# A change to a kernel

A Trainium2 kernel in raw Bass. Each change is traced through the code before it is run; then its result is given, and at the end why.

## The inputs

The reference program's inputs, by name, type and shape:

~~~text
x: float32 [4, 1024, 512]
ctx_1024: float32 [4, 1024, 512]
L0_xattn_Wq: float32 [512, 512]
L0_xattn_Wk: float32 [512, 512]
L0_xattn_Wv: float32 [512, 512]
L0_xattn_bv: float32 [512]
L0_xattn_Wo: float32 [512, 512]
L0_xattn_bo: float32 [512]
L0_ffn_controller: float32 [512, 32, 4]
L0_ffn_f1: float32 [512, 32, 4, 32]
L0_ffn_bias: float32 [32, 4, 32]
L0_ffn_f2: float32 [32, 4, 32, 512]
~~~

## The kernel

This version passes the check below. Parts that the changes do not touch are left out, as marked.

~~~python
from contextlib import ExitStack
import concourse.bass as bass
from concourse import mybir
F32 = mybir.dt.float32
F32R = mybir.dt.float32r
BF16 = mybir.dt.bfloat16
ALU = mybir.AluOpType
ACT = mybir.ActivationFunctionType
AX = mybir.AxisListType
P = 128
B, S, D = 4, 1024, 512
H, HD = 16, 32
HG = 4
NG = H // HG
T = B * S
CH = 512
NCH = T // CH
KD = D // P
TT = CH // P
E, ES = 32, 4
NE = E * ES
F = 32
GT = E
NGR = T // GT
E4 = NE // 4
# ... lines 26 to 31 stand in the diff
    m = Plan()
    m.q_hi = nc.dram_tensor("q_hi", (NG, P, T), F32).ap()
# ... lines 34 to 39 stand in the diff
    m.x2 = nc.dram_tensor("x_mid", (T, D), F32).ap()
    m.xn = nc.dram_tensor("x_mid_norm", (T, D), F32).ap()
# ... lines 42 to 173 stand in the diff
                body(0, True, False)
                with act.Fori(1, NCH - 1) as c:
                    body(c, False, False)
                body(NCH - 1, False, True)
            @block.vector
            def _(dve):
# ... lines 180 to 249 stand in the diff
                with dve.Fori(1, NCH - 1) as c:
                    body(c, False, False)
# ... lines 252 to 303 stand in the diff
    STEPS = [(0, 0), (0, 3), (0, 1), (0, 2)] + [(1, j) for j in (4, 0, 5, 1, 6, 2, 7, 3)]
    NS = len(STEPS)
    SPAN = [(max(CH * sh, P * j), CH * (sh + 1) - max(CH * sh, P * j)) for sh, j in STEPS]
    TOGETHER = [CH // w if w <= CH // 2 else 1 for _, w in SPAN]
    UNITS = [HG // n for n in TOGETHER]
    UNIT0 = [sum(UNITS[:k]) for k in range(NS + 1)]
    DIAG = [k for k, (sh, j) in enumerate(STEPS) if P * j >= CH * sh]
    CHUNKS = [(h, i, 0, (i + 1) * P, True) for h in range(HG) for i in range(ST // 2)]
    EARLY = len(CHUNKS)
    for h in range(HG):
        for i in range(ST // 2, ST):
            CHUNKS.append((h, i, 0, CH, False))
            CHUNKS.append((h, i, CH, (i + 1) * P - CH, True))
    NC = len(CHUNKS)
    TRIED = [sum(c[3] for c in CHUNKS[:n] if c[4]) for n in range(NC + 1)]
    SINGLE = 3
    GROUPS = [[[k] for k in range(NS)] if it < SINGLE else [[k, k + 1] for k in range(0, NS, 2)] for it in range(NIT)]
    LEFT = [21, 12, 5] + [0] * (NIT - 3)
    TURN_LATE = [3, 3, 2] + [0] * (NIT - 3)
    PROLOGUE = NC - LEFT[0]
    SLOTS_P = 4
    MASK0 = {k: sum(UNITS[i] for i in DIAG[:n]) for n, k in enumerate(DIAG)}
    MASKS = sum(UNITS[k] for k in DIAG)
    FULL = [k for k, (sh, j) in enumerate(STEPS) if P * j < CH * sh]
# ... lines 328 to 332 left out
    TURN_SLOT = 2
# ... lines 334 to 340 left out
    def plan():
        length = [3.44 * SPAN[k][1] / CH + 0.4 + 4 * max(0.12, SPAN[(k + 1) % NS][1] / 2400) for k in range(NS)]
        takes, turn_early = [], []
        for it in range(NIT):
            long = [sum(length[k] for k in group) if it < SINGLE else 1.0 for group in GROUPS[it]]
            last, stop = len(long) - 1, TURN_LATE[it]
# ... lines 347 to 353 left out
            room = [sum(long[stop:i + 1]) / sum(long[stop:]) for i in range(len(long))]
# ... lines 355 to 364 left out
    TAKES, TURN_EARLY = plan()
    BEFORE, total = {}, PROLOGUE
    for it in range(NIT):
        for g in range(len(GROUPS[it])):
            BEFORE[it, g] = total
            total += TAKES[it][g]
    RINGS = {}
    with ExitStack() as ctx:
        def sb(name, shape, dt):
# ... lines 374 to 388 stand in the diff
        mx_l = sb("mx_l", [P, HG * ST // 2], F32)
        m_row = [sb(f"m_row{i}", [HG * ST // 2, P], F32R) for i in range(2)]
        o_sb = sb("o_sb", [P, 2, CH], F32)
        d_sb = sb("d_sb", [P, 2, CH], F32)
        d_t = sb("d_t", [P, 2, NB, 32], F32)
        r_t = sb("r_t", [P, 2, NB], F32)
        r_sb = sb("r_sb", [P, 2, CH], F32)
        o_n = sb("o_n", [P, 2, CH], F32)
# ... lines 397 to 408 stand in the diff
        joined = sem("joined")
        step_done = sem("step_done")
        values_done = sem("values_done")
        mx_filled = sem("mx_filled")
        mx_read = sem("mx_read")
# ... lines 414 to 420 left out
        spread = sem("spread")
# ... lines 422 to 435 left out
        for it in range(NIT):
            for g in range(len(GROUPS[it])):
                first = sum(portions(TAKES[it][g], 2 * HG)[:TURN_SLOT])
                if it < SINGLE and g == TURN_LATE[it]:
                    place("turn", 2 * it + 1)
                if g == TURN_EARLY[it]:
                    place("turn", 2 * it + 2)
                for n in range(TAKES[it][g]):
                    if n == first and it >= SINGLE and g == TURN_LATE[it]:
                        place("turn", 2 * it + 1)
# ... lines 446 to 481 stand in the diff
                                 o_n[:, half]).then_inc(o_stored[half], 16)
                def place_row(turn):
                    it, late = turn // 2, turn % 2
                    sp.wait_ge(m_row_ready, turn + 1)
                    sp.dma_start(qs[it % SLOTS][R:R + 1, late].rearrange("p h s -> p (h s)").bitcast(F32),
                                 m_row[late][:].bitcast(F32)).then_inc(m_placed, 16)
                place_row(0)
                load(sp, 1)
                for it in range(NIT):
                    place_row(2 * it + 1)
                    if it > 0:
                        store(it - 1, 1)
                    if it >= SINGLE and it + 1 < NIT:
# ... lines 495 to 500 stand in the diff
                    store(it, 0)
                store(NIT - 1, 1)
                for half in range(2):
                    sp.wait_ge(o_stored[half], 16 * NIT)
            @block.gpsimd
            def _(pool):
                for i in range(SLOTS):
                    pool.memset(ks[i][R:R + 1].bitcast(F32), 1.0).then_inc(row_ready, 1)
                pool.wait_ge(row_ready, SLOTS)
                pool.wait_ge(const_in, 48)
                def mask(it, k):
                    e0, m = ident[:, 0:1], TOGETHER[k]
                    for u in range(UNITS[k]):
                        pool.wait_ge(exp_done, it * UNIT0[NS] + UNIT0[k] + u + 1)
                        if STEPS[k][1] == 0:
                            pool.tensor_tensor(pt[:, k % SLOTS_P, u, 0:1], e0, e0, ALU.mult)
                            part = pt[:, k % SLOTS_P, u, 1:P]
                            pool.affine_select(part, part, [[1, P - 1]], ALU.is_ge, 0.0, base=0,
                                               channel_multiplier=-1).then_inc(masked, 1)
                        else:
                            part = pt[:, k % SLOTS_P, u * m:(u + 1) * m, 0:P]
                            pool.affine_select(part, part, [[0, m], [1, P]], ALU.is_ge, 0.0, base=-1,
                                               channel_multiplier=-1).then_inc(masked, 1)
                def join(it, n):
                    if n == 1 and it > 0:
                        pool.wait_ge(step_done, it * NS)
                    for h in range(HG):
                        pool.wait_ge(exp_done, it * UNIT0[NS] + UNIT0[FULL[n]] + h + 1)
                        if n > 1:
                            pool.wait_ge(joined, (it * JOINS + n - 2) * HG + h + 1)
                        first = pt[:, FULL[0] % SLOTS_P, h] if n == 1 else p_sum[:, h]
                        pool.tensor_tensor(p_sum[:, h], first, pt[:, FULL[n] % SLOTS_P, h], ALU.add).then_inc(joined, 1)
                def divide(it, half):
                    pool.wait_ge(spread, it * 2 + half + 1)
                    pool.wait_ge(o_read, (it * 2 + half) * 2 + 2)
                    if it > 0:
                        pool.wait_ge(o_stored[half], it * 16)
                    pool.tensor_tensor(o_n[:, half], o_sb[:, half], r_sb[:, half], ALU.mult).then_inc(divided, 1)
                for it in range(NIT):
                    for k in DIAG:
                        mask(it, k)
                        if k in (4, 8):
                            half = 1 if k == 4 else 0
# ... lines 544 to 549 left out
            def _(dve):
                dve.memset(ones[:], 1.0).then_inc(const_ready, 1)
                dve.memset(ban[:, 0:CH - P], 0.0).then_inc(const_ready, 1)
                dve.wait_ge(const_in, 48)
                dve.wait_ge(const_ready, 2)
                def invert(it, half):
                    n = it * 2 + half
                    dve.wait_ge(o_read, n * 2 + 2)
                    dve.transpose(d_t[:, half].rearrange("p b c -> p (b c)"), d_sb[:, half]).then_inc(d_turned, 1)
                    dve.wait_ge(d_turned, n + 1)
                    dve.reciprocal(r_t[:, half], d_t[:, half, :, 0]).then_inc(inverted, 1)
# ... lines 561 to 563 left out
                    dve.transpose(r_sb[:, half], r_t[:, half].unsqueeze(2).broadcast_to([P, NB, 32])
                                  ).then_inc(spread, 1)
                def maximum(n):
# ... lines 567 to 576 left out
                    if diag:
                        dve.tensor_tensor_reduce(tried[:, TRIED[c]:TRIED[c] + w], got, ban0[:] if i == 0 else ban[:, CH - w:CH],
                                                 1.0, -3e38, ALU.add, ALU.max, to[:, col:col + 1]).then_inc(mx_read, 1)
# ... lines 580 to 588 left out
                for it in range(NIT):
                    for g in range(len(GROUPS[it])):
                        if g in inversions(it):
                            half = inversions(it)[g]
# ... lines 593 to 598 left out
            def _(act):
                def negate(turn):
                    it, late = turn // 2, turn % 2
# ... lines 602 to 747 left out
def route(nc, a, m, keep):
    NT = T // P
    GQ = P // GT
    CHAIN = 7
    XR = 3
    MID, END = 2, 3
    with ExitStack() as ctx:
        def sb(name, shape, dt):
            return ctx.enter_context(nc.sbuf_tensor(name, shape, dt))
        def sem(name):
            return ctx.enter_context(nc.semaphore(name))
# ... lines 759 to 763 left out
        ident = sb("ident3", [P, P], F32)
# ... lines 765 to 770 left out
        xn = sb("xn3", [P, XR, D], F32)
        xn_t = sb("xn_t", [P, 2, KD, P], F32)
        stats = sb("stats3", [P, 6], F32)
        mv = sb("mv3", [P, 2], F32)
        ve = sb("ve3", [P, 1], F32)
        half = sb("half_ve3", [P, 1], F32)
        sd = sb("sd3", [P, 1], F32)
        r0 = sb("r03", [P, 1], F32)
        r1 = sb("r13", [P, 1], F32)
        rstd = sb("rstd3", [P, 1], F32)
        best = sb("best", [P, GQ], F32)
        pick_t = sb("pick_t", [P, XR, P], F32)
        bank = ctx.enter_context(nc.psum_tensor("p3_bank", [P, 8, 512], F32))
        A, TB, LB, DB = 0, 2, 4, 6
        const_in = sem("c3_in")
# ... lines 786 to 796 left out
        chain = sem("chain3")
        sd_done = sem("sd3_done")
        xn_done = sem("xn3_done")
        turned = sem("turned")
# ... lines 801 to 924 left out
                def link(i, n, ins):
                    ins.then_inc(chain, 1)
                    dve.wait_ge(chain, i * CHAIN + n)
# ... lines 928 to 959 left out
                def moments(i):
                    dve.wait_ge(chain, i * CHAIN + 1)
                    dve.bn_aggr(mv[:], stats[:]).then_inc(chain, 1)
# ... lines 963 to 1034 left out
def experts(nc, a, m, kept):
    NT = T // P
    GQ = P // GT
    TS = 4
    SETS = NT // TS
    EQ = 4
    NQ = E4 // EQ
    UT = 4
    XR, SR = 3, 4
    HALVES = 2
    DH = D // HALVES
    UNITS = B * HALVES
    CHUNKS = DH // P
# ... lines 1048 to 1051 left out
    RING = 3
    ONCE = 32
    SUM = 2 * RING
    SUMS = [(h * CHUNKS + ch, b * 2 + w) for b in range(B) for h in range(HALVES) for ch in range(CHUNKS) for w in range(2)]
    with ExitStack() as ctx:
        def sb(name, shape, dt):
            return ctx.enter_context(nc.sbuf_tensor(name, shape, dt))
        def sem(name):
            return ctx.enter_context(nc.semaphore(name))
# ... lines 1061 to 1065 left out
        bank = ctx.enter_context(nc.psum_tensor("p4_bank", [P, 8, 512], F32))
# ... lines 1067 to 1075 left out
        hi_done = sem("xd_hi_done")
        lo_done = sem("xd_lo_done")
# ... lines 1078 to 1084 left out
        x_in = [sem(f"x4_in{i}") for i in range(XR)]
# ... lines 1086 to 1089 left out
        turned = sem("y_turned")
# ... lines 1091 to 1099 left out
        with nc.Block() as block:
# ... lines 1101 to 1167 left out
            def _(act):
# ... lines 1169 to 1176 left out
                def activate(n):
                    act.wait_ge(inner_done, (KD - 1) * NQ + n + 1)
                    part = inner[:, n * EQ:(n + 1) * EQ]
# ... lines 1180 to 1215 left out
            def _(dve):
                def add_up(k, n):
                    part = inner[:, n * EQ:(n + 1) * EQ]
                    got = bank[:, n].rearrange("p (e g) -> p e g", e=EQ)
                    dve.wait_ge(hidden, k * NQ + n + 1)
                    if k == 0:
                        dve.tensor_tensor(part, got, bias[:, n * EQ:(n + 1) * EQ].unsqueeze(2).broadcast_to([P, EQ, NGR]),
                                          ALU.add).then_inc(inner_done, 1)
                    else:
                        dve.wait_ge(inner_done, (k - 1) * NQ + n + 1)
                        dve.tensor_tensor(part, got, part, ALU.add).then_inc(inner_done, 1)
                def turn(u, ch):
# ... lines 1228 to 1233 left out
                    ins.then_inc(turned, 1)
# ... lines 1235 to 1246 left out
            def _(pe):
                def gather(k, n):
                    if k > 0:
                        pe.wait_ge(lo_done, (k - 1) * SETS + n + 1)
# ... lines 1251 to 1255 left out
                    for t in range(TS):
                        i = n * TS + t
                        for x in (x_hi, x_lo):
                            for g in range(GQ):
                                part = slice(g * GT, (g + 1) * GT)
                                mm = pe.matmul(bank[:, n % 2 * GQ + g, t * NE:(t + 1) * NE], x[part, i], pick_tok[part, i],
                                               start=x is x_hi, stop=x is x_lo, tile_position=(g * GT, 0))
                    mm.then_inc(gathered, 1)
                def layer_one(k):
# ... lines 1265 to 1268 left out
                    for n in range(NQ):
                        for e in range(EQ):
                            for q in range(4):
                                es = e * IDX + n // 2 * 8 + q // 2 * 4 + n % 2 * 2 + q % 2
                                mm = pe.matmul(bank[q * F:(q + 1) * F, n, e * NGR:(e + 1) * NGR],
                                               f1[:, k % 2, es * F:(es + 1) * F], disp[:, es], start=True, stop=True,
                                               tile_position=(0, q * F), skip_group_check=True)
                        mm.then_inc(hidden, 1)
                def make(u, pair):
# ... lines 1278 to 1284 left out
                    else:
                        pe.wait_ge(inner_done, (KD - 1) * NQ + n * 2 + 2)
                    for i in range(2):
                        for q in range(qp * 2, qp * 2 + 2):
                            part = slice(q * F, (q + 1) * F)
                            for c in range(4):
                                e = (mp * 2 + i) * 4 + c
                                mm = pe.matmul(bank[c * GT:(c + 1) * GT, n % RING * 2 + q % 2, i * DH:(i + 1) * DH],
                                               inner[part, e, b * GT:(b + 1) * GT], f2[e // PIECE][part, e % PIECE, h * DH:(h + 1) * DH],
                                               start=True, stop=True, tile_position=(q * F, c * GT), skip_group_check=True)
                    mm.then_inc(made, 1)
                def combine(u, ch):
                    for w in range(2):
                        v = (u * CHUNKS + ch) * 2 + w
                        if v == 0:
                            pe.wait_ge(pick_in, 16 * 4)
                            pe.wait_ge(inner_done, KD * NQ)
                        if w == 0:
                            pe.wait_ge(turned, u * CHUNKS + ch + 1)
                        if v >= 2:
                            pe.wait_ge(sum_kept, v - 1)
                        for n in range(UT):
                            i = SUMS[v][1] * UT + n
                            for g in range(GQ):
                                mm = pe.matmul(bank[g * GT:(g + 1) * GT, SUM + v % 2, n * P:(n + 1) * P],
                                               pick[:, i, g * GT:(g + 1) * GT], y_rows[ch][:, ((w * UT + n) * GQ + g) // 2, :, g % 2],
                                               start=True, stop=True, tile_position=(0, g * GT))
                        mm.then_inc(summed, 1)
# ... lines 1313 to 1318 left out
                for u in range(UNITS):
                    for pair in range(PAIRS):
                        if u + 1 < UNITS:
                            make(u + 1, pair)
                        if pair == 1 and u > 0:
                            combine(u - 1, 1)
                        if pair == 4:
# ... lines 1326 to 1333 stand in the diff
        keep = Plan()
        keep.inner = sb("inner", [P, E4, NGR], F32)
        keep.pick_at = nc.sbuf_base
        keep.pick_tok = sb("pick_tok", [P, T // P, NE], F32R)
        keep.x_hi_at = nc.sbuf_base
        keep.x_hi = sb("x_hi", [P, T // P, P], F32R)
        keep.x_lo_at = nc.sbuf_base
        keep.x_lo = sb("x_lo", [P, T // P, P], F32R)
        keep.f1_at = nc.sbuf_base
# ... lines 1343 to 1345 left out
        keep.raw_in = ctx.enter_context(nc.semaphore("xn_raw_in"))
        route(nc, a, m, keep)
        experts(nc, a, m, keep)
def layout(**inputs):
    import numpy as np
    def arr(x):
        return np.ascontiguousarray(np.asarray(x))
    i = inputs
    ctx = arr(i["ctx_1024"])
    r = np.arange(P)
    ban = np.where(r[:, None] >= r[None, :], np.float32(MASKED), np.float32(0))
    ban0 = ban.copy()
    ban0[0, 0] = 0.0
# ... lines 1359 to 1364 stand in the diff
        "wo_t": arr(arr(i["L0_xattn_Wo"]).T),
        "bv": arr(i["L0_xattn_bv"]),
        "bo": arr(i["L0_xattn_bo"]),
        "controller": arr(i["L0_ffn_controller"]).reshape(D, NE),
        "f1": arr(i["L0_ffn_f1"]).reshape(D, NE * F),
        "bias_col": arr(arr(i["L0_ffn_bias"]).reshape(4, 4, 2, 2, 2, F).transpose(2, 4, 5, 1, 3, 0)).reshape(P, E4),
        "f2": arr(arr(i["L0_ffn_f2"]).reshape(4, 4, 2, 2, 2, F, D).transpose(2, 4, 5, 1, 3, 0, 6)).reshape(P, E4, D),
        "ident": np.eye(P, dtype=np.float32),
        "mask_st": arr(np.stack([ban.T, ban0.T])),
# ... lines 1374 to 1389 left out
~~~

## The check

Each version is built for the chip and then run in the instruction-level simulator with its race detector on. The run must end, and the outputs must be finite and agree with the reference within bounds. A version can fail by a data race, a semaphore race, a deadlock, NaN or inf, wrong values, a read of memory that it has not written, or a refusal by the build. The simulator fills memory that was never written with NaN and refuses most reads of bytes that still belong to an earlier tile.

## Change 1, to the kernel above

~~~diff
--- before.py
+++ after.py
@@ -26,6 +26,7 @@
 EPS = 1e-5
 SCALE = float(HD) ** -0.5
 MASKED = -1e30
+SLOTS = 3
 class Plan:
     pass
 def scratch(nc):
@@ -34,6 +35,7 @@
     m.q_lo = nc.dram_tensor("q_lo", (NG, P, T), F32).ap()
     m.k_hi = nc.dram_tensor("k_hi", (NG, P, T), F32).ap()
     m.k_lo = nc.dram_tensor("k_lo", (NG, P, T), F32).ap()
+    m.mean_rstd = nc.dram_tensor("mean_rstd_rows", (NCH, 2, CH), F32).ap()
     m.v = nc.dram_tensor("v_rows", (T, D), F32).ap()
     m.o = nc.dram_tensor("o_t", (NG, P, T), F32).ap()
     m.pick = nc.dram_tensor("pick_rows", (T // P, NE, P), F32).ap()
@@ -42,132 +44,214 @@
     return m
 def held(eng, value):
     return value if isinstance(value, int) else eng.snap(value)
-def project(nc, a, m):
+def room(nc, ctx):
+    def sb(name, shape, dt):
+        return ctx.enter_context(nc.sbuf_tensor(name, shape, dt))
+    def sem(name):
+        return ctx.enter_context(nc.semaphore(name))
+    r = Plan()
+    r.ks_at = -(-nc.sbuf_base // 64) * 64
+    r.ks = [sb(f"k_stack{i}", [P, HG, S], F32R) for i in range(SLOTS)]
+    r.qs_at = nc.sbuf_base
+    r.qs = [sb(f"q_stack{i}", [P, 2, HG, CH], F32R) for i in range(SLOTS)]
+    r.vt_at = nc.sbuf_base
+    r.vt = [sb(f"v_tile{i}", [P, S // P, P], F32) for i in range(SLOTS)]
+    r.pt = sb("p_t", [P, 4, HG, CH], F32)
+    r.p_sum = sb("p_sum", [P, HG, CH], F32)
+    r.ban_at = nc.sbuf_base
+    r.ban = sb("ban", [P, CH], F32)
+    r.ban0 = sb("ban0", [P, P], F32)
+    r.tried_at = nc.sbuf_base
+    r.tried = sb("tried", [P, HG * 2 * CH // P * (CH // P + 1) // 2 * P], BF16)
+    r.ident = sb("ident2", [P, P], F32)
+    r.rest_at = nc.sbuf_base
+    r.q_stored = sem("q_stored")
+    r.const_in = sem("const_in")
+    r.first_in = sem("first_in")
+    r.rest_in = sem("rest_in")
+    r.loaded = [sem(f"loaded{i}") for i in range(SLOTS)]
+    return r
+def fetch_q(eng, m, r, it, half, done):
+    b, g, slot = it // NG, it % NG, it % SLOTS
+    for n, part in enumerate((m.q_hi, m.q_hi, m.q_lo)):
+        src = part.rearrange("g (h p) (b s) -> b g p h s", p=HD, b=B)[b, g, :, :, half * CH:(half + 1) * CH]
+        eng.dma_start(r.qs[slot][n * HD:(n + 1) * HD, half].bitcast(F32), src).then_inc(done, 16)
+def fetch_k(eng, m, r, it, cols, done):
+    b, g, slot = it // NG, it % NG, it % SLOTS
+    for n, part in enumerate((m.k_hi, m.k_lo, m.k_hi)):
+        src = part.rearrange("g (h p) (b s) -> b g p h s", p=HD, b=B)[b, g, :, :, cols]
+        eng.dma_start(r.ks[slot][n * HD:(n + 1) * HD, :, cols].bitcast(F32), src).then_inc(done, 16)
+def fetch_v(eng, m, r, it):
+    src = m.v.rearrange("(b t p) (g n) -> b g p t n", b=B, p=P, g=NG)[it // NG, it % NG]
+    eng.dma_start(r.vt[it % SLOTS][:], src).then_inc(r.loaded[it % SLOTS], 16)
+def project(nc, a, m, r):
     with ExitStack() as ctx:
-        def sb(name, shape, dt):
-            return ctx.enter_context(nc.sbuf_tensor(name, shape, dt))
+        def at(name, shape, dt, offset):
+            return nc.alloc_sbuf_tensor_at(name, shape, dt, offset=offset)
         def sem(name):
             return ctx.enter_context(nc.semaphore(name))
-        w_raw = sb("w_raw", [P, 3, KD, D], F32)
-        w_hi = sb("w_hi", [P, 3, KD, D], F32R)
-        w_lo = sb("w_lo", [P, 3, KD, D], F32R)
-        bv_row = sb("bv_row", [P, D], F32)
-        ident = sb("ident", [P, P], F32)
-        x_in = sb("x_in", [P, TT, D], F32)
-        xn = sb("xn", [P, TT, D], F32)
-        c_in = sb("c_in", [P, KD, CH], F32)
-        c_hi = sb("c_hi", [P, KD, CH], F32R)
-        c_lo = sb("c_lo", [P, KD, CH], F32R)
-        t_hi = sb("t_hi", [P, KD, CH], F32R)
-        t_lo = sb("t_lo", [P, KD, CH], F32R)
-        k_hi = sb("k_hi_s", [P, NG, CH], F32R)
-        k_lo = sb("k_lo_s", [P, NG, CH], F32R)
-        q_hi = sb("q_hi_s", [P, NG, CH], F32R)
-        q_lo = sb("q_lo_s", [P, NG, CH], F32R)
-        v_out = sb("v_out", [P, TT, D], F32)
-        stats = sb("stats", [P, TT, 6], F32)
-        mv = sb("mv", [P, TT, 2], F32)
-        ve = sb("ve", [P, TT], F32)
-        sd = sb("sd", [P, TT], F32)
-        r0 = sb("r0", [P, TT], F32)
-        r1 = sb("r1", [P, TT], F32)
-        r2 = sb("r2", [P, TT], F32)
-        rstd = sb("rstd", [P, TT], F32)
-        gate = sb("gate", [P, 1], F32)
+        TILE = KD * CH * 4
+        w_raw = at("w_raw", [P, 3, KD, D], F32, r.ks_at)
+        w_hi = at("w_hi", [P, 3, KD, D], F32R, r.qs_at - 3 * TILE)
+        x_in = at("x_in", [P, TT, D], F32, r.qs_at)
+        c_in = at("c_in", [P, KD, CH], F32, r.qs_at + TILE)
+        x_t = at("x_t", [P, KD, CH], F32, r.qs_at + 2 * TILE)
+        bv_row = at("bv_row", [P, D], F32, r.qs_at + 3 * TILE)
+        q_hi = at("q_hi_s", [P, NG, CH], F32R, r.qs_at + 4 * TILE)
+        q_lo = at("q_lo_s", [P, NG, CH], F32R, r.qs_at + 5 * TILE)
+        spread = at("mean_rstd", [P, 2, CH], F32, r.vt_at)
+        late = r.vt_at + 2 * CH * 4
+        t_hi = at("t_hi", [P, KD, CH], F32R, late)
+        t_lo = at("t_lo", [P, KD, CH], F32R, late + TILE)
+        c_hi = at("c_hi", [P, KD, CH], F32R, late + 2 * TILE)
+        c_lo = at("c_lo", [P, KD, CH], F32R, late + 3 * TILE)
+        k_hi = at("k_hi_s", [P, NG, CH], F32R, late + 4 * TILE)
+        k_lo = at("k_lo_s", [P, NG, CH], F32R, late + 5 * TILE)
+        v_out = at("v_out", [P, TT, D], F32, r.tried_at)
+        small = r.tried_at + TILE
+        stats = at("stats", [P, TT, 6], F32, small)
+        mv = at("mv", [P, TT, 2], F32, small + 128)
+        ve = at("ve", [P, TT], F32, small + 192)
+        sd = at("sd", [P, TT], F32, small + 224)
+        r0 = at("r0", [P, TT], F32, small + 256)
+        r1 = at("r1", [P, TT], F32, small + 288)
+        r2 = at("r2", [P, TT], F32, small + 320)
+        gate = at("gate", [P, 1], F32, small + 352)
+        w_lo = at("w_lo", [P, 3, KD, D], F32R, r.rest_at)
         bank = ctx.enter_context(nc.psum_tensor("p1_bank", [P, 8, 512], F32))
-        W_ORDER = (1, 2, 0)
-        consts_in = sem("consts_in")
-        w_in = [sem(f"w_in{i}") for i in range(3)]
+        piece_in = [sem(f"piece_in{k}") for k in range(KD)]
+        piece_hi = sem("piece_hi")
+        piece_lo = sem("piece_lo")
+        bv_in = sem("bv_in")
+        w_in = [sem("wq_in"), None, sem("wv_in")]
         w_hi_done = sem("w_hi_done")
         w_lo_done = sem("w_lo_done")
         x_loaded = sem("x_loaded")
+        x_t_loaded = sem("x_t_loaded")
         c_loaded = sem("c_loaded")
         c_hi_done = sem("c_hi_done")
         c_lo_done = sem("c_lo_done")
         chain = sem("chain")
         sd_ready = sem("sd_ready")
-        xn_ready = sem("xn_ready")
+        spread_out = sem("spread_out")
+        spread_in = sem("spread_in")
+        less_mean = sem("less_mean")
+        x_t_ready = sem("x_t_ready")
+        t_hi_done = sem("t_hi_done")
+        t_lo_done = sem("t_lo_done")
         filled = sem("filled")
         hi_done = sem("hi_done")
         lo_done = sem("lo_done")
         k_stored = sem("k_stored")
-        q_stored = sem("q_stored")
         v_stored = sem("v_stored")
+        q_stored = r.q_stored
         xr = a.x.rearrange("b s d -> (b s) d").rearrange("(c t p) d -> c p t d", t=TT, p=P)
+        xt = a.x_t.rearrange("c (k p) s -> c p k s", p=P)
         cr = a.ctx_t.rearrange("c (k p) s -> c p k s", p=P)
+        wr = [w.rearrange("(k p) n -> p k n", p=P) for w in (a.wq_t, a.wk_t, a.wv_t)]
         vr = m.v.rearrange("(c t p) d -> c p t d", t=TT, p=P)
+        row_out = m.mean_rstd.rearrange("c n (t p) -> c p t n", p=P)
         by_chunk = {n: x.rearrange("g p (c s) -> c p g s", c=NCH) for n, x in
                     (("k_hi", m.k_hi), ("k_lo", m.k_lo), ("q_hi", m.q_hi), ("q_lo", m.q_lo))}
-        GPC = 16
-        APC = 12
+        GPC = 12
+        APC = 8
         CHAIN = 8
+        HALVES = [slice(0, KD // 2), slice(KD // 2, KD)]
         with nc.Block() as block:
             @block.sync
             def _(sp):
+                def mean_rstd(c, c_plus):
+                    sp.wait_ge(chain, held(sp, c * CHAIN + CHAIN))
+                    sp.dma_start(row_out[c], mv[:], allow_slow_non_contiguous=True).then_inc(spread_out, 16)
+                    sp.wait_ge(spread_out, held(sp, c_plus * 16))
+                    sp.dma_start(spread[:], m.mean_rstd[c].unsqueeze(0).broadcast_to([P, 2, CH])).then_inc(spread_in, 16)
+                for k in range(KD):
+                    sp.dma_start(c_in[:, k], cr[0][:, k]).then_inc(piece_in[k], 16)
+                    sp.dma_start(w_raw[:, 1, k], wr[1][:, k]).then_inc(piece_in[k], 16)
                 sp.dma_start(x_in[:], xr[0]).then_inc(x_loaded, 16)
-                sp.dma_start(ident[:], a.ident).then_inc(consts_in, 16)
-                sp.dma_start(bv_row[:], a.bv.unsqueeze(0).broadcast_to([P, D])).then_inc(consts_in, 16)
-                sp.dma_start(c_in[:], cr[0]).then_inc(c_loaded, 16)
-                for i in W_ORDER:
-                    w = (a.wq_t, a.wk_t, a.wv_t)[i]
-                    sp.dma_start(w_raw[:, i], w.rearrange("(k p) n -> p k n", p=P)).then_inc(w_in[i], 16)
-                def body(c, last):
-                    cur, nxt = held(sp, c), held(sp, c + 1)
-                    x_free, k_done = held(sp, c * TT + TT), held(sp, c * GPC + 8)
-                    v_done, q_done = held(sp, c * GPC + 12), held(sp, c * GPC + 16)
+                sp.dma_start(w_raw[:, 2], wr[2]).then_inc(w_in[2], 16)
+                sp.dma_start(bv_row[:], a.bv.unsqueeze(0).broadcast_to([P, D])).then_inc(bv_in, 16)
+                sp.dma_start(w_raw[:, 0], wr[0]).then_inc(w_in[0], 16)
+                sp.dma_start(x_t[:], xt[0]).then_inc(x_t_loaded, 16)
+                mean_rstd(0, 1)
+                def body(c, first, last):
+                    cur, nxt, after = held(sp, c), held(sp, c + 1), held(sp, c + 2)
                     if not last:
-                        sp.wait_ge(xn_ready, x_free)
+                        sp.wait_ge(chain, held(sp, c * CHAIN + 1))
                         sp.dma_start(x_in[:], xr[nxt]).then_inc(x_loaded, 16)
-                        sp.wait_ge(c_lo_done, nxt)
+                        if first:
+                            sp.wait_ge(piece_lo, 2 * KD)
+                        else:
+                            sp.wait_ge(c_lo_done, cur)
                         sp.dma_start(c_in[:], cr[nxt]).then_inc(c_loaded, 16)
-                    sp.wait_ge(lo_done, k_done)
+                    sp.wait_ge(lo_done, held(sp, c * GPC + 4))
                     sp.dma_start(by_chunk["k_hi"][cur], k_hi[:].bitcast(F32)).then_inc(k_stored, 16)
                     sp.dma_start(by_chunk["k_lo"][cur], k_lo[:].bitcast(F32)).then_inc(k_stored, 16)
-                    sp.wait_ge(lo_done, v_done)
+                    if last:
+                        first_round()
+                    else:
+                        sp.wait_ge(t_lo_done, held(sp, c * 2 + 2))
+                        sp.dma_start(x_t[:], xt[nxt]).then_inc(x_t_loaded, 16)
+                        mean_rstd(nxt, after)
+                    sp.wait_ge(lo_done, held(sp, c * GPC + 8))
                     sp.dma_start(vr[cur], v_out[:]).then_inc(v_stored, 16)
-                    sp.wait_ge(lo_done, q_done)
+                    sp.wait_ge(lo_done, held(sp, c * GPC + 12))
                     sp.dma_start(by_chunk["q_hi"][cur], q_hi[:].bitcast(F32)).then_inc(q_stored, 16)
                     sp.dma_start(by_chunk["q_lo"][cur], q_lo[:].bitcast(F32)).then_inc(q_stored, 16)
-                with sp.Fori(0, NCH - 1) as c:
-                    body(c, False)
-                body(NCH - 1, True)
+                def first_round():
+                    sp.wait_ge(q_stored, 32 * (NCH - 1))
+                    sp.wait_ge(k_stored, 32 * (NCH - 1))
+                    sp.wait_ge(v_stored, 16 * (NCH - 1))
+                    sp.wait_ge(w_lo_done, 2)
+                    sp.wait_ge(piece_lo, 2 * KD)
+                    sp.wait_ge(chain, (NCH - 1) * CHAIN + 1)
+                    sp.wait_ge(c_lo_done, NCH - 1)
+                    sp.wait_ge(x_t_ready, 2 * NCH)
+                    fetch_q(sp, m, r, 0, 0, r.first_in)
+                    fetch_k(sp, m, r, 0, slice(0, CH), r.first_in)
+                    sp.dma_start(r.ban[:, CH - P:CH], a.mask_st[0]).then_inc(r.const_in, 16)
+                    sp.dma_start(r.ban0[:], a.mask_st[1]).then_inc(r.const_in, 16)
+                    sp.dma_start(r.ident[:], a.ident).then_inc(r.const_in, 16)
+                    fetch_q(sp, m, r, 0, 1, r.rest_in)
+                    fetch_k(sp, m, r, 0, slice(CH, S), r.rest_in)
+                    fetch_v(sp, m, r, 0)
+                body(0, True, False)
+                with sp.Fori(1, NCH - 1) as c:
+                    body(c, False, False)
+                body(NCH - 1, False, True)
                 sp.wait_ge(k_stored, 32 * NCH)
                 sp.wait_ge(v_stored, 16 * NCH)
-                sp.wait_ge(q_stored, 32 * NCH)
             @block.scalar
             def _(act):
-                def weight_hi(n):
-                    i = W_ORDER[n]
+                def weight_hi(i):
                     act.wait_ge(w_in[i], 16)
                     act.copy(w_hi[:, i], w_raw[:, i]).then_inc(w_hi_done, 1)
-                def next_chunk_sd(c):
+                def chunk_sd(c):
                     act.wait_ge(chain, c * CHAIN + 3)
                     act.activation(sd[:], ve[:], ACT.Sqrt).then_inc(sd_ready, 1)
-                def next_chunk_hi(c, first):
-                    act.wait_ge(c_loaded, 16 * c + 16)
-                    if not first:
-                        act.wait_ge(filled, (c - 1) * GPC + 12)
-                    act.copy(c_hi[:], c_in[:]).then_inc(c_hi_done, 1)
-                next_chunk_sd(0)
-                next_chunk_hi(0, True)
+                for k in range(KD):
+                    act.wait_ge(piece_in[k], 32)
+                    act.copy(c_hi[:, k], c_in[:, k]).then_inc(piece_hi, 1)
+                    act.copy(w_hi[:, 1, k], w_raw[:, 1, k]).then_inc(piece_hi, 1)
+                chunk_sd(0)
+                weight_hi(2)
                 weight_hi(0)
                 def body(c, first, last):
-                    for k in range(KD):
-                        act.wait_ge(filled, c * GPC + k + 1)
-                        act.copy(t_hi[:, k], bank[:, k]).then_inc(hi_done, 1)
-                    if first:
-                        weight_hi(1)
-                        weight_hi(2)
                     for g in range(NG):
-                        act.wait_ge(filled, c * GPC + 4 + g + 1)
+                        act.wait_ge(filled, c * GPC + g + 1)
                         if not first and g == 0:
                             act.wait_ge(k_stored, 32 * c)
                         act.copy(k_hi[:, g], bank[:, 4 + g]).then_inc(hi_done, 1)
+                    for n, half in enumerate(HALVES):
+                        act.wait_ge(x_t_ready, c * 2 + n + 1)
+                        act.copy(t_hi[:, half], x_t[:, half]).then_inc(t_hi_done, 1)
                     if not last:
-                        next_chunk_sd(c + 1)
-                        next_chunk_hi(c + 1, False)
+                        chunk_sd(c + 1)
+                        act.wait_ge(c_loaded, 16 * c + 16)
+                        act.wait_ge(filled, c * GPC + 8)
+                        act.copy(c_hi[:], c_in[:]).then_inc(c_hi_done, 1)
                     for g in range(NG):
-                        act.wait_ge(filled, c * GPC + 12 + g + 1)
+                        act.wait_ge(filled, c * GPC + 8 + g + 1)
                         if not first and g == 0:
                             act.wait_ge(q_stored, 32 * c)
                         act.copy(q_hi[:, g], bank[:, 4 + g]).then_inc(hi_done, 1)
@@ -180,70 +264,79 @@
                 def link(c, n, ins):
                     ins.then_inc(chain, 1)
                     dve.wait_ge(chain, c * CHAIN + n)
-                def ln_rstd(c, n):
-                    dve.wait_ge(sd_ready, c + 1)
-                    link(c, n, dve.reciprocal(r0[:], sd[:]))
-                    link(c, n + 1, dve.tensor_tensor(r1[:], r0[:], r0[:], ALU.mult))
-                    link(c, n + 2, dve.tensor_tensor(r2[:], r1[:], ve[:], ALU.mult))
-                    link(c, n + 3, dve.tensor_scalar(r1[:], r2[:], -0.5, 1.5, ALU.mult, ALU.add))
-                    link(c, n + 4, dve.tensor_tensor(rstd[:], r0[:], r1[:], ALU.mult))
-                def ln_apply(c, t, first):
-                    if not first and t == 0:
-                        dve.wait_ge(filled, (c - 1) * GPC + 4)
-                    dve.tensor_scalar(xn[:, t], x_in[:, t], mv[:, t, 0:1], rstd[:, t:t + 1],
-                                      ALU.subtract, ALU.mult).then_inc(xn_ready, 1)
-                def ctx_lo(c, first):
-                    dve.wait_ge(c_hi_done, c + 1)
-                    dve.tensor_tensor(c_lo[:], c_in[:], c_hi[:].bitcast(F32), ALU.subtract).then_inc(c_lo_done, 1)
-                def stats_all(c):
+                def moments(c, first):
                     dve.wait_ge(x_loaded, 16 * c + 16)
                     for t in range(TT):
                         ins = dve.bn_stats(stats[:, t], x_in[:, t])
                     link(c, 1, ins)
                     dve.memset(gate[:], 0.0)
+                    if not first:
+                        dve.wait_ge(spread_out, 16 * c)
                     for t in range(TT):
                         ins = dve.bn_aggr(mv[:, t], stats[:, t])
                     link(c, 2, ins)
                     link(c, 3, dve.tensor_scalar(ve[:], mv[:, :, 1], EPS, None, ALU.add))
-                stats_all(0)
-                ln_rstd(0, 4)
-                for t in range(TT):
-                    ln_apply(0, t, True)
-                ctx_lo(0, True)
-                def weight_lo(n):
-                    i = W_ORDER[n]
+                def rstd(c):
+                    dve.wait_ge(sd_ready, c + 1)
+                    link(c, 4, dve.reciprocal(r0[:], sd[:]))
+                    link(c, 5, dve.tensor_tensor(r1[:], r0[:], r0[:], ALU.mult))
+                    link(c, 6, dve.tensor_tensor(r2[:], r1[:], ve[:], ALU.mult))
+                    link(c, 7, dve.tensor_scalar(r1[:], r2[:], -0.5, 1.5, ALU.mult, ALU.add))
+                    dve.tensor_tensor(mv[:, :, 1], r0[:], r1[:], ALU.mult).then_inc(chain, 1)
+                def normalise(c):
+                    dve.wait_ge(x_t_loaded, 16 * c + 16)
+                    dve.wait_ge(spread_in, 16 * c + 16)
+                    for half in HALVES:
+                        dve.tensor_tensor(x_t[:, half], x_t[:, half],
+                                          spread[:, 0].unsqueeze(1).broadcast_to([P, KD // 2, CH]),
+                                          ALU.subtract).then_inc(less_mean, 1)
+                    for n, half in enumerate(HALVES):
+                        dve.wait_ge(less_mean, c * 2 + n + 1)
+                        dve.tensor_tensor(x_t[:, half], x_t[:, half],
+                                          spread[:, 1].unsqueeze(1).broadcast_to([P, KD // 2, CH]),
+                                          ALU.mult).then_inc(x_t_ready, 1)
+                def weight_lo(n, i):
                     dve.wait_ge(w_hi_done, n + 1)
                     dve.tensor_tensor(w_lo[:, i], w_raw[:, i], w_hi[:, i].bitcast(F32),
                                       ALU.subtract).then_inc(w_lo_done, 1)
-                weight_lo(0)
+                for k in range(KD):
+                    dve.wait_ge(piece_hi, 2 * k + 1)
+                    dve.tensor_tensor(c_lo[:, k], c_in[:, k], c_hi[:, k].bitcast(F32),
+                                      ALU.subtract).then_inc(piece_lo, 1)
+                    dve.wait_ge(piece_hi, 2 * k + 2)
+                    dve.tensor_tensor(w_lo[:, 1, k], w_raw[:, 1, k], w_hi[:, 1, k].bitcast(F32),
+                                      ALU.subtract).then_inc(piece_lo, 1)
+                moments(0, True)
+                rstd(0)
+                weight_lo(0, 2)
+                weight_lo(1, 0)
                 def body(c, first, last):
-                    for k in range(KD):
-                        dve.wait_ge(hi_done, c * APC + k + 1)
-                        dve.tensor_tensor(t_lo[:, k], bank[:, k], t_hi[:, k].bitcast(F32),
-                                          ALU.subtract).then_inc(lo_done, 1)
-                    if first:
-                        dve.wait_ge(consts_in, 32)
-                        weight_lo(1)
-                        weight_lo(2)
                     for g in range(NG):
-                        dve.wait_ge(hi_done, c * APC + 4 + g + 1)
+                        if g == 2:
+                            normalise(c)
+                        dve.wait_ge(hi_done, c * APC + g + 1)
                         dve.tensor_tensor(k_lo[:, g], bank[:, 4 + g], k_hi[:, g].bitcast(F32),
                                           ALU.subtract).then_inc(lo_done, 1)
-                    if not last:
-                        stats_all(c + 1)
+                    for n, half in enumerate(HALVES):
+                        dve.wait_ge(t_hi_done, c * 2 + n + 1)
+                        dve.tensor_tensor(t_lo[:, half], x_t[:, half], t_hi[:, half].bitcast(F32),
+                                          ALU.subtract).then_inc(t_lo_done, 1)
+                    if first:
+                        dve.wait_ge(bv_in, 16)
                     for t in range(TT):
-                        dve.wait_ge(filled, c * GPC + 8 + t + 1)
+                        dve.wait_ge(filled, c * GPC + 4 + t + 1)
                         if not first and t == 0:
                             dve.wait_ge(v_stored, 16 * c)
                         dve.tensor_tensor(v_out[:, t], bank[:, t], bv_row[:], ALU.add).then_inc(lo_done, 1)
                         if not last and t == 0:
-                            ln_rstd(c + 1, 4)
-                        if not last:
-                            ln_apply(c + 1, t, False)
+                            moments(c + 1, False)
+                        if not last and t == 1:
+                            rstd(c + 1)
                     if not last:
-                        ctx_lo(c + 1, False)
+                        dve.wait_ge(c_hi_done, c + 1)
+                        dve.tensor_tensor(c_lo[:], c_in[:], c_hi[:].bitcast(F32), ALU.subtract).then_inc(c_lo_done, 1)
                     for g in range(NG):
-                        dve.wait_ge(hi_done, c * APC + 8 + g + 1)
+                        dve.wait_ge(hi_done, c * APC + 4 + g + 1)
                         dve.tensor_tensor(q_lo[:, g], bank[:, 4 + g], q_hi[:, g].bitcast(F32),
                                           ALU.subtract).then_inc(lo_done, 1)
                 body(0, True, False)
@@ -252,52 +345,50 @@
                 body(NCH - 1, False, True)
             @block.tensor
             def _(pe):
-                pe.wait_ge(consts_in, 32)
-                def split_product(out, lhs, rhs):
-                    for k in range(KD):
+                def split_product(out, lhs, rhs, ks):
+                    for k in ks:
                         (lh, ll), (rh, rl) = lhs(k), rhs(k)
                         pe.matmul(out, lh, rh, start=(k == 0), stop=False)
                         pe.matmul(out, lh, rl, start=False, stop=False)
                         mm = pe.matmul(out, ll, rh, start=False, stop=(k == KD - 1))
-                    mm.then_inc(filled, 1)
+                    if ks[-1] == KD - 1:
+                        mm.then_inc(filled, 1)
+                def keys(g, ks):
+                    split_product(bank[:, 4 + g],
+                                  lambda k: [w[:, 1, k, g * P:(g + 1) * P] for w in (w_hi, w_lo)],
+                                  lambda k: [c_hi[:, k], c_lo[:, k]], ks)
                 def body(c, first):
-                    pe.wait_ge(xn_ready, c * TT + TT)
-                    for k in range(KD):
+                    if first:
+                        for k in range(KD):
+                            pe.wait_ge(piece_lo, 2 * k + 2)
+                            for g in range(NG):
+                                keys(g, [k])
+                        pe.wait_ge(w_lo_done, 1)
+                    else:
+                        pe.wait_ge(c_lo_done, c)
+                        for g in range(NG):
+                            pe.wait_ge(lo_done, (c - 1) * GPC + 8 + g + 1)
+                            keys(g, range(KD))
+                    for t in range(TT):
                         if not first:
-                            pe.wait_ge(lo_done, (c - 1) * GPC + 8 + k + 1)
-                        for t in range(TT):
-                            mm = pe.transpose(bank[:, k, t * P:(t + 1) * P], xn[:, t, k * P:(k + 1) * P], ident[:])
-                        mm.then_inc(filled, 1)
-                    pe.wait_ge(c_lo_done, c + 1)
-                    if first:
-                        pe.wait_ge(w_lo_done, 1)
-                    for g in range(NG):
-                        if not first:
-                            pe.wait_ge(lo_done, (c - 1) * GPC + 12 + g + 1)
-                        split_product(bank[:, 4 + g],
-                                      lambda k: [w[:, 1, k, g * P:(g + 1) * P] for w in (w_hi, w_lo)],
-                                      lambda k: [c_hi[:, k], c_lo[:, k]])
+                            pe.wait_ge(lo_done, (c - 1) * GPC + 4 + t + 1)
+                        split_product(bank[:, t],
+                                      lambda k: [x[:, k, t * P:(t + 1) * P] for x in (c_hi, c_lo)],
+                                      lambda k: [w_hi[:, 2, k], w_lo[:, 2, k]], range(KD))
                     if first:
                         pe.wait_ge(w_lo_done, 2)
-                    for t in range(TT):
-                        pe.wait_ge(lo_done, c * GPC + t + 1)
-                        split_product(bank[:, t],
-                                      lambda k: [x[:, k, t * P:(t + 1) * P] for x in (c_hi, c_lo)],
-                                      lambda k: [w_hi[:, 2, k], w_lo[:, 2, k]])
-                    if first:
-                        pe.wait_ge(w_lo_done, 3)
+                    pe.wait_ge(t_lo_done, c * 2 + 2)
                     for g in range(NG):
-                        pe.wait_ge(lo_done, c * GPC + 4 + g + 1)
+                        pe.wait_ge(lo_done, c * GPC + g + 1)
                         split_product(bank[:, 4 + g],
                                       lambda k: [w[:, 0, k, g * P:(g + 1) * P] for w in (w_hi, w_lo)],
-                                      lambda k: [t_hi[:, k], t_lo[:, k]])
+                                      lambda k: [t_hi[:, k], t_lo[:, k]], range(KD))
                 body(0, True)
                 with pe.Fori(1, NCH) as c:
                     body(c, False)
-def attend(nc, a, m):
+def attend(nc, a, m, r):
     NIT = B * NG
     ST = S // P
-    SLOTS = 3
     R = 3 * HD
     NB = CH // 32
     LOADS = 10 * 16
@@ -374,15 +465,7 @@
             return ctx.enter_context(nc.sbuf_tensor(name, shape, dt))
         def sem(name):
             return ctx.enter_context(nc.semaphore(name))
-        ks = [sb(f"k_stack{i}", [P, HG, S], F32R) for i in range(SLOTS)]
-        qs = [sb(f"q_stack{i}", [P, 2, HG, CH], F32R) for i in range(SLOTS)]
-        vt = [sb(f"v_tile{i}", [P, ST, P], F32) for i in range(SLOTS)]
-        pt = sb("p_t", [P, SLOTS_P, HG, CH], F32)
-        p_sum = sb("p_sum", [P, HG, CH], F32)
-        ban = sb("ban", [P, CH], F32)
-        ban0 = sb("ban0", [P, P], F32)
-        tried = sb("tried", [P, TRIED[NC]], BF16)
-        ident = sb("ident2", [P, P], F32)
+        ks, qs, vt, pt, p_sum, ban, ban0, tried, ident = r.ks, r.qs, r.vt, r.pt, r.p_sum, r.ban, r.ban0, r.tried, r.ident
         ones = sb("ones", [P, HD], F32)
         mx_e = sb("mx_e", [P, HG * ST // 2], F32)
         mx_ab = sb("mx_ab", [P, 2, HG * ST // 2], F32)
@@ -397,12 +480,9 @@
         bank = ctx.enter_context(nc.psum_tensor("p2_bank", [P, 8, 512], F32))
         SR, MR = 3, 3
         SB, MX, OB, DB = 0, 3, 6, 7
-        const_in = sem("const_in")
+        const_in, first_in, rest_in, loaded = r.const_in, r.first_in, r.rest_in, r.loaded
         const_ready = sem("const_ready")
         row_ready = sem("row_ready")
-        first_in = sem("first_in")
-        rest_in = sem("rest_in")
-        loaded = [sem(f"loaded{i}") for i in range(SLOTS)]
         scored = sem("scored")
         exp_done = sem("exp_done")
         masked = sem("masked")
@@ -446,36 +526,15 @@
                     place("chunk", BEFORE[it, g] + n)
                 if TAKES[it][g] <= first and it >= SINGLE and g == TURN_LATE[it]:
                     place("turn", 2 * it + 1)
-        def load_q(eng, it, half, done):
-            b, g, slot = it // NG, it % NG, it % SLOTS
-            for r, part in enumerate((m.q_hi, m.q_hi, m.q_lo)):
-                src = part.rearrange("g (h p) (b s) -> b g p h s", p=HD, b=B)[b, g, :, :, half * CH:(half + 1) * CH]
-                eng.dma_start(qs[slot][r * HD:(r + 1) * HD, half].bitcast(F32), src).then_inc(done, 16)
-        def load_k(eng, it, cols, done):
-            b, g, slot = it // NG, it % NG, it % SLOTS
-            for r, part in enumerate((m.k_hi, m.k_lo, m.k_hi)):
-                src = part.rearrange("g (h p) (b s) -> b g p h s", p=HD, b=B)[b, g, :, :, cols]
-                eng.dma_start(ks[slot][r * HD:(r + 1) * HD, :, cols].bitcast(F32), src).then_inc(done, 16)
-        def load_v(eng, it):
-            src = m.v.rearrange("(b t p) (g n) -> b g p t n", b=B, p=P, g=NG)[it // NG, it % NG]
-            eng.dma_start(vt[it % SLOTS][:], src).then_inc(loaded[it % SLOTS], 16)
         def load(eng, it):
             done = loaded[it % SLOTS]
-            load_q(eng, it, 0, done)
-            load_k(eng, it, slice(0, S), done)
-            load_q(eng, it, 1, done)
-            load_v(eng, it)
+            fetch_q(eng, m, r, it, 0, done)
+            fetch_k(eng, m, r, it, slice(0, S), done)
+            fetch_q(eng, m, r, it, 1, done)
+            fetch_v(eng, m, r, it)
         with nc.Block() as block:
             @block.sync
             def _(sp):
-                load_q(sp, 0, 0, first_in)
-                load_k(sp, 0, slice(0, CH), first_in)
-                sp.dma_start(ban[:, CH - P:CH], a.mask_st[0]).then_inc(const_in, 16)
-                sp.dma_start(ban0[:], a.mask_st[1]).then_inc(const_in, 16)
-                sp.dma_start(ident[:], a.ident).then_inc(const_in, 16)
-                load_q(sp, 0, 1, rest_in)
-                load_k(sp, 0, slice(CH, S), rest_in)
-                load_v(sp, 0)
                 def store(it, half):
                     sp.wait_ge(divided, it * 2 + half + 1)
                     sp.dma_start(m.o.rearrange("g p (b s) -> b g p s", b=B)[it // NG, it % NG][:, half * CH:(half + 1) * CH],
@@ -495,6 +554,8 @@
                         place_row(2 * it + 2)
                     if it + 2 < NIT:
                         sp.wait_ge(step_done, it * NS + FETCH)
+                        if it == 0:
+                            sp.wait_ge(r.q_stored, 32 * NCH)
                         load(sp, it + 2)
                     if it < SINGLE:
                         place_row(2 * it + 2)
@@ -1326,8 +1387,10 @@
                             combine(u, 0)
                 combine(UNITS - 1, 1)
 def build(nc, a, m):
-    project(nc, a, m)
-    attend(nc, a, m)
+    with ExitStack() as ctx:
+        shared = room(nc, ctx)
+        project(nc, a, m, shared)
+        attend(nc, a, m, shared)
     with ExitStack() as ctx:
         def sb(name, shape, dt):
             return ctx.enter_context(nc.sbuf_tensor(name, shape, dt))
@@ -1359,6 +1422,7 @@
     out = {
         "x": arr(i["x"]),
         "ctx_t": arr(ctx.reshape(NCH, CH, D).transpose(0, 2, 1)),
+        "x_t": arr(arr(i["x"]).reshape(NCH, CH, D).transpose(0, 2, 1)),
         "wq_t": arr(arr(i["L0_xattn_Wq"]).T),
         "wk_t": arr(arr(i["L0_xattn_Wk"]).T),
         "wv_t": arr(arr(i["L0_xattn_Wv"]).T),
~~~

### Trace

**Step 1. Hunks in order.**
- `SLOTS = 3` becomes global.
- `m.mean_rstd` is new DRAM of shape (8, 2, 512).
- `room` allocates the attention buffers and the semaphores `q_stored`, `const_in`, `first_in`, `rest_in`, `loaded`. `fetch_q/k/v` replace `load_q/k/v`.
- `project` places its tensors by address over that room. PE transposes and `xn` go; `x_t`, `spread`, and per-k `piece_*` semaphores arrive. GPC goes from 16 to 12, APC from 12 to 8.
- SP gains `mean_rstd` and `first_round`; its end loses the wait on `q_stored`.
- ACT, DVE and PE bodies are reordered.
- `attend` takes `r`, loses its first loads, and gains `sp.wait_ge(r.q_stored, 32 * NCH)`.
- `build` nests both phases; `layout` gains `x_t`.

**Step 2. Address map, relative to `ks_at`.** ks slots are 4·1024·4 = 16384 B, so 0..49152. qs takes 49152..98304 and vt 98304..110592 (4096 each). pt runs to 143360, p_sum to 151552, ban to 153600, ban0 to 154112. `tried` has 4·2·512//128·5//2·128 = 10240 elements. Summing the diagonal chunks gives 4·(1280+1280) = 10240, the same, so 20480 B to 174592. ident ends at 175104, which is `rest_at`.

TILE is 8192:
- w_raw 0..24576, w_hi 24576..49152.
- x_in 49152, c_in 57344, x_t 65536, bv_row 73728..75776, q_hi 81920, q_lo 90112..98304.
- spread 98304..102400, then t_hi, t_lo, c_hi, c_lo, k_hi, k_lo up to 151552, exactly where ban starts.
- v_out 154112..162304, small tensors after it: stats 96 B in 128, mv 32 B in 64, the rest at most 16 B in 32.
- w_lo 175104..199680.

No two projection tensors overlap. The top is under about 208 KiB (212992) by over 12 KiB. How `alloc_sbuf_tensor_at` treats `sbuf_base` is not printed.

**Step 3. Does `first_round` overwrite live data?** It writes qs[0] = 49152..65536, which is x_in and c_in; ks[0] = 0..16384, which is w_raw 0 and 1; vt[0], which is spread; ban, ban0 and ident, which are unused.
- x_in: the only reader is `bn_stats`; `chain >= 57` is chunk 7's.
- c_in: `c_lo` runs for chunks 1..7, seven increments, and `c_lo_done >= 7` waits for all. The ACT read precedes through `c_hi_done`.
- w_raw: `w_lo_done >= 2` and `piece_lo >= 8` follow all DVE reads, and ACT's through `w_hi_done` and `piece_hi`.
- spread: `x_t_ready >= 16` follows both multiplies of chunk 7.

w_hi, still read by PE for chunk 7's queries, begins at 24576, outside ks[0].

**Step 4. Are the DRAM rows landed, and are those counts unambiguous?** Iteration 0 reads batch 0, chunks 0 and 1. `q_stored >= 224` and `v_stored >= 112` come before chunk 7's stores are issued, so only seven chunks can supply them. For `k_stored >= 224`, chunk 7's two stores are already in flight. Could their partial increments meet it? The Trainium skill's DMA page warns of just that for DMAs sharing a semaphore. Here ACT waited `k_stored, 32 * c` = 224 before its first chunk 7 copy, then hi_done, lo_done 88, then SP issued the stores. The value was 224 before the first new increment, so this is closed by ACT's wait.

**Step 5. The last q store crosses the phase.** SP issues chunk 7's q stores and leaves without waiting. They read qs[2] (81920..98304) and write chunk 7 rows. In attend, `load(sp, 1)` touches slot 1 and batch 0. `place_row(0)` and `place_row(1)` touch qs[0], `place_row(2)` qs[1]. The first writer of qs[2] is `load(sp, 2)`, after `r.q_stored >= 256`; `place_row(4)` comes later on SP. The pool memset touches ks only, row 96. `q_stored` belongs to the outer context, so its number is not recycled.

**Step 6. Other attend writers.** Final PE work leads through filled 96, hi_done 64 and lo_done 96 to SP, and SP then waits `k_stored` 256 and `v_stored` 128. Thus slot 1 loads over x_t, w_raw, w_hi and t_hi are ordered. pt, p_sum, tried and the rest area are written by other engines after the block ends; that edge is the block's own join, which is not printed but phases share memory on it.

**Step 7. Statistics loop.** chain gets 8 increments: stats, aggr, ve, r0, r1, r2, r1, mv. SP waits 8c+8, stores mv, waits `spread_out` 16(c+1), reads the DRAM back. That is the completion wait the Trainium skill's DMA page requires between dependent DMAs. For mv reuse, `moments(c+1)` waits `spread_out` 16(c+1), so c+1 stores are complete before `bn_aggr`. For spread reuse, SP first waits `t_lo_done` 2c+2, which follows `t_hi_done` and x_t_ready 2c+2. The same wait covers x_t. In `normalise`, each in-place multiply waits its `less_mean`, with 2c+1 and 2c+2. The same-engine hazard is therefore fenced.

Values: column s of x_t is token t·128+p, and `row_out` maps (t p) alike. mv[:, :, 1] becomes r0·r1 after r2 has read ve.

**Step 8. Counts on PE, ACT, DVE.** Chunk 0: PE waits piece_lo 2, 4, 6, 8 and runs keys for four banks each; start at k=0 only, each bank its own group, filled 1..4 at k=3. Values write banks 0..3 to filled 8, queries banks 4..7 after lo_done g+1, to filled 12. Chunk 1: keys wait lo_done 9..12, values lo_done 5..8. At c=7 the last values are 96 and 64. Both PSUM readers are serial, since DVE waits hi_done.
- c_hi reuse: ACT waits filled 12c+8, after keys and values; c_lo follows c_hi_done.
- t_hi reuse: ACT has already passed filled 12(c-1)+12 for the former chunk; t_lo follows t_hi_done.
- Weight order: ACT does 2 then 0, DVE `weight_lo(0, 2)` then `(1, 0)`, PE waits 1 for values and 2 for queries.
- k_lo, q_lo and v_out overwrites follow k_stored, q_stored 32c and v_stored 16c.

**Step 9. Can it lock?** Start: SP's `mean_rstd(0, 1)` needs chain 8; DVE gets there after the pieces, with ACT's `chunk_sd(0)` also after its pieces. Middle, c=3: DVE normalise(3) needs spread_in 64, issued in SP body 2. SP body 2 needs chain 32, from DVE v steps t=0 and t=1 of body 2, and sd from ACT after its t_hi copies. These need v_stored 32, issued in SP body 1. No edge points forward. In body 7, `first_round` needs normalise(7), whose loads came in body 6, and nothing SP has yet to issue.

**Step 10. Legality and names.** The two-input DVE operations in SBUF all start at partition 0, so the quadrant hang cannot arise. The projection's matmul operands stay F32R. `mean_rstd` writes 4-byte runs, 1024 elements, far from 65,535 per engine. `first_round` is defined before `body` is called; `room` inside `plan()` is local there. The declaration of `a.x_t` and any `r` in omitted attend lines are not printed. SP holds more snapped values than before, and register allocation is not shown.

**Step 11. Weighing.** No fault appears in the printed lines. The riskiest access is the reuse of qs[2] while chunk 7's q stores may still read it, closed by `sp.wait_ge(r.q_stored, 32 * NCH)`; next is the early fetch, closed by the eight waits of `first_round`. What remains is a build refusal in unseen parts or a hazard at the block's join. The forecast is that it should pass.

Verdict before the run: it passes the check (chance of passing: 83 in 100).

### Result

The version was refused by the build.

~~~text
ValueError: Unable to balance aps with more than 3 dims for APs mean_rstd_rows and mv_66 with shapes [128, 4, 2, 1] and [128, 8, 1, 1]; aps [[1, 128], [128, 4], [512, 2], [1, 1]] and [[8, 128], [1, 8], [1, 1], [1, 1]]
  line 1392, in build: project(nc, a, m, shared)
  line 161, in project: @block.sync
  line 176, in _: mean_rstd(0, 1)
  line 165, in mean_rstd: sp.dma_start(row_out[c], mv[:], allow_slow_non_contiguous=True).then_inc(spread_out, 16)
~~~

## Trying a fix

The build cannot balance the DMA in `mean_rstd` within three dimensions. `row_out` permutes `m.mean_rstd` to `c p t n`, so `row_out[c]` is `mean_rstd_rows` with [1, 128], [128, 4], [512, 2] plus the unit dimension [1, 1]. No neighbouring pair of these merges. `mv[:]` is eight contiguous values per partition, but the DRAM side alone has four dimensions. The faulty line is the single `sp.dma_start(row_out[c], mv[:], ...)`. A repair has to remove `t` or `n` from each transfer. One DMA per `n` leaves partitions, four tokens and a unit, and keeps the DRAM layout that the three-dimensional broadcast reads. Two completions then add 32 per chunk, so both waits on `spread_out` must count 32. The other printed transfers of the change fit three dimensions.

~~~diff
--- before.py
+++ after.py
@@ -163,6 +163,8 @@
                 def mean_rstd(c, c_plus):
                     sp.wait_ge(chain, held(sp, c * CHAIN + CHAIN))
-                    sp.dma_start(row_out[c], mv[:], allow_slow_non_contiguous=True).then_inc(spread_out, 16)
-                    sp.wait_ge(spread_out, held(sp, c_plus * 16))
+                    for n in range(2):
+                        sp.dma_start(row_out[c][:, :, n], mv[:, :, n],
+                                     allow_slow_non_contiguous=True).then_inc(spread_out, 16)
+                    sp.wait_ge(spread_out, held(sp, c_plus * 32))
                     sp.dma_start(spread[:], m.mean_rstd[c].unsqueeze(0).broadcast_to([P, 2, CH])).then_inc(spread_in, 16)
                 for k in range(KD):
@@ -272,5 +274,5 @@
                     dve.memset(gate[:], 0.0)
                     if not first:
-                        dve.wait_ge(spread_out, 16 * c)
+                        dve.wait_ge(spread_out, 32 * c)
                     for t in range(TT):
                         ins = dve.bn_aggr(mv[:, t], stats[:, t])
~~~

Each store now has [1, 128], [128, 4], [1, 1] in DRAM against [8, 128], [2, 4], [1, 1] in SBUF, which fits. The broadcast read and the next `bn_aggr` both wait for the full 32 increments per chunk, and the next pair of stores is issued only after SP's own wait, so no partial count can pass. No space is added. The remaining risk is a second refusal further on, in code that the build had not reached, or a race across the two blocks. Chance of passing: 73 in 100.

The patched version passed the check.

The run confirms that the two stores are accepted by the build and that counts of 32 pass both waits; it was not run on a chip. The patch cures the fault for the check and gives up the single transfer. "A repair has to remove `t` or `n`" is false: a DRAM row order of (p t n) would keep one store with both sides contiguous per partition, with `normalise` reading `spread` through a permuted view. That alternative was not run.

## Why change 1 failed

The rule comes from the message: the two patterns of one DMA must be balanced in at most three dims. That neighbouring dims within a partition fold where the outer step equals the inner step times its count is read from the patterns it prints: `mv[:]`, four by two, appears there as [1, 8]. `allow_slow_non_contiguous=True` did not lift that limit. Before the change `mv` stayed in SBUF and fed `ln_apply` as per-partition scalars, so no such store existed.

On a chip. The build refuses this version, so no program exists and nothing reaches a chip.

The trace in hindsight. Step 10 is where it went wrong. It tested the new store as "`mean_rstd` writes 4-byte runs, 1024 elements, far from 65,535 per engine". The descriptor count is right, but the store was taken as legal on that count, and its pattern was never written as step and count pairs. Step 7 came close: it checked that `row_out` maps (t p) to the right tokens, which is true, and stopped at the values.

The rearrange and the shape `(NCH, 2, CH)` are printed, so the steps, the lack of a fold and the non-contiguous last dim could be had before any run. The limit itself is a builder rule that the message supplies. Step 11 then said "No fault appears in the printed lines" and placed the refusal risk "in unseen parts"; both are wrong, since the refused line is printed. The order that step 7 found, store, wait, read back, is kept in the patched version with the doubled count, and the check passed it.

To carry over. When a change adds a DMA or alters the pattern of one, above all through a transposing rearrange, write both sides as step and count pairs, fold what folds, add a unit dim where the last dim is non-contiguous, and check that matching the two sides needs no more than 3 dims.
